# Pacing of the per-pair indirect gathers on the GpSimd queue of the fused GNN kernel

A Trainium2 kernel in raw Bass, reviewed for correctness before it was run.

## The reference

~~~python
import numpy as np
import jax
import jax.numpy as jnp
def _softmax(x, axis=-1):
    return jax.nn.softmax(x, axis=axis)
def _gelu(x):
    return jax.nn.gelu(x, approximate=True)
def _silu(x):
    return jax.nn.silu(x)
def _sigmoid(x):
    return jax.nn.sigmoid(x)
def _layernorm(x, axis=-1, eps=1e-05):
    m = jnp.mean(x, axis=axis, keepdims=True)
    v = jnp.var(x, axis=axis, keepdims=True)
    return (x - m) / jnp.sqrt(v + eps)
def _scatter_add(tgt, idx, src, axis=0):
    return tgt.at[idx].add(src)
def _segment_sum(src, seg, n):
    return jax.ops.segment_sum(src, seg, n)
kernel_name = 'mk_gnn_resnorm_d1_gnn_r8_6c7342'
def setup_inputs(seed: int=0):
    np.random.seed(seed)
    _w = jnp.asarray
    def _rec_inputs():
        import jax
        import jax.numpy as jnp
        _gk = jax.random.key(seed)
        x = -0.0005121 + 1.001 * jax.random.normal(jax.random.fold_in(_gk, 1), (12500, 64), jnp.float32)
        _s = jax.random.randint(jax.random.fold_in(_gk, 2), (100000,), 0, 12500, jnp.int32)
        _d = jax.random.randint(jax.random.fold_in(_gk, 3), (100000,), 0, 12500, jnp.int32)
        _loop = jnp.arange(12500, dtype=jnp.int32)
        src = jnp.concatenate([_s, _d, _loop])
        dst = jnp.concatenate([_d, _s, _loop])
        _o = jnp.argsort(dst, stable=True)
        src = src[_o]
        dst = dst[_o]
        edge_attr_32 = 0.000216709 + 1.00012 * jax.random.normal(jax.random.fold_in(_gk, 12), (212500, 32), jnp.float32)
        return (x, src, dst, edge_attr_32)
    x, src, dst, edge_attr_32 = _rec_inputs()
    def _L0_gnn_setup():
        import jax, jax.numpy as jnp
        import numpy as np
        N_NODES = 6250
        N_EDGES = 100000
        D_NODE = 64
        D_EDGE = 32
        D_HID = 128
        def _mlp(x, W1, b1, W2, b2):
            return jax.nn.relu(x @ W1 + b1) @ W2 + b2
        key = jax.random.key(seed)
        ks = jax.random.split(key, 12)
        inp = {'nodes': jax.random.normal(ks[0], (N_NODES, D_NODE), dtype=jnp.float32), 'row': jax.random.randint(ks[1], (N_EDGES,), 0, N_NODES, dtype=jnp.int32), 'col': jax.random.randint(ks[2], (N_EDGES,), 0, N_NODES, dtype=jnp.int32), 'edge_features': jax.random.normal(ks[3], (N_EDGES, D_EDGE), dtype=jnp.float32)}
        d_in_msg = 2 * D_NODE + D_EDGE
        inp['mW1'] = jax.random.normal(ks[4], (d_in_msg, D_HID), dtype=jnp.float32) / np.sqrt(d_in_msg)
        inp['mb1'] = jnp.zeros((D_HID,), dtype=jnp.float32)
        inp['mW2'] = jax.random.normal(ks[5], (D_HID, D_NODE), dtype=jnp.float32) / np.sqrt(D_HID)
        inp['mb2'] = jnp.zeros((D_NODE,), dtype=jnp.float32)
        d_in_upd = 2 * D_NODE
        inp['uW1'] = jax.random.normal(ks[6], (d_in_upd, D_HID), dtype=jnp.float32) / np.sqrt(d_in_upd)
        inp['ub1'] = jnp.zeros((D_HID,), dtype=jnp.float32)
        inp['uW2'] = jax.random.normal(ks[7], (D_HID, D_NODE), dtype=jnp.float32) / np.sqrt(D_HID)
        inp['ub2'] = jnp.zeros((D_NODE,), dtype=jnp.float32)
        return inp
    _L0_gnn_all = _L0_gnn_setup()
    _L0_gnn_in = {k: v for k, v in _L0_gnn_all.items() if k in ('mW1', 'mb1', 'mW2', 'mb2', 'uW1', 'ub1', 'uW2', 'ub2')}
    del _L0_gnn_all
    return {'x': x, 'src': src, 'dst': dst, 'edge_attr_32': edge_attr_32, 'L0_gnn_mW1': _L0_gnn_in['mW1'], 'L0_gnn_mb1': _L0_gnn_in['mb1'], 'L0_gnn_mW2': _L0_gnn_in['mW2'], 'L0_gnn_mb2': _L0_gnn_in['mb2'], 'L0_gnn_uW1': _L0_gnn_in['uW1'], 'L0_gnn_ub1': _L0_gnn_in['ub1'], 'L0_gnn_uW2': _L0_gnn_in['uW2'], 'L0_gnn_ub2': _L0_gnn_in['ub2']}
def reference(x, src, dst, edge_attr_32, L0_gnn_mW1, L0_gnn_mb1, L0_gnn_mW2, L0_gnn_mb2, L0_gnn_uW1, L0_gnn_ub1, L0_gnn_uW2, L0_gnn_ub2):
    import jax
    import jax.numpy as jnp
    def _L0_gnn_ref(nodes, row, col, edge_features, mW1, mb1, mW2, mb2, uW1, ub1, uW2, ub2):
        import jax, jax.numpy as jnp
        import numpy as np
        N_NODES = 6250
        N_EDGES = 100000
        D_NODE = 64
        D_EDGE = 32
        D_HID = 128
        def _mlp(x, W1, b1, W2, b2):
            return jax.nn.relu(x @ W1 + b1) @ W2 + b2
        msg_in = jnp.concatenate([nodes[row], nodes[col], edge_features], axis=-1)
        messages = _mlp(msg_in, mW1, mb1, mW2, mb2)
        aggregated = jax.ops.segment_sum(messages, col, num_segments=nodes.shape[0])
        upd_in = jnp.concatenate([nodes, aggregated], axis=-1)
        return _mlp(upd_in, uW1, ub1, uW2, ub2)
    x = _layernorm(x + _L0_gnn_ref(x, src, dst, edge_attr_32, L0_gnn_mW1, L0_gnn_mb1, L0_gnn_mW2, L0_gnn_mb2, L0_gnn_uW1, L0_gnn_ub1, L0_gnn_uW2, L0_gnn_ub2), axis=-1)
    return x
_drawn_inputs = setup_inputs
def setup_inputs(seed=0):
    import zlib
    import numpy as np
    out = dict(_drawn_inputs(seed))
    spreads = {'L0_gnn_mb1': (0.0, 0.1),
     'L0_gnn_mb2': (0.0, 0.1),
     'L0_gnn_ub1': (0.0, 0.437),
     'L0_gnn_ub2': (0.0, 0.358)}
    factors = {}
    for name, (base, spread) in spreads.items():
        noise = np.random.default_rng([zlib.crc32(name.encode()), seed]).standard_normal(out[name].shape)
        drawn = base * np.exp(spread * noise) if base else spread * noise
        out[name] = jnp.asarray(drawn.astype(out[name].dtype))
    for name, factor in factors.items():
        out[name] = (out[name] * factor).astype(out[name].dtype)
    return out
~~~

## The kernel before

This version passed the check below.

Parts that the change does not touch are left out, as marked.

~~~python
from contextlib import ExitStack
from itertools import count as count_up
import concourse.bass as bass
from concourse import mybir
F32 = mybir.dt.float32
I32 = mybir.dt.int32
U8 = mybir.dt.uint8
ALU = mybir.AluOpType
ACT = mybir.ActivationFunctionType
AX_X = mybir.AxisListType.X
P = 128
N, E = 12500, 212500
D, DE, H = 64, 32, 128
EPS = 1e-5
TILES = 4
GE = TILES * P
PT = 2 * TILES
PW = PT * P
NG = -(-E // GE)
PAIRS = -(-E // PW)
SLOTS = 4
ITERS = PAIRS // SLOTS
LAST_PAIR = PAIRS - 1
LAST_COUNT = E - LAST_PAIR * PW
TAIL = LAST_COUNT - GE
ET = -(-E // P)
WIN = P - DE
WMAX = N - WIN
NC = 256
NP = NC // 2
CHUNKS = N // NC
LAST = (N - CHUNKS * NC) // 2
LAG = 6
ENDS = CHUNKS + 1 - (ITERS - LAG)
TURN = 8
RING = TURN * NC
DEG = 96
BLOCKS = CHUNKS + 1
PLACE_MAX = N - 1 + CHUNKS * NC
XZ = (BLOCKS - 1) * 2 * NC + 2 * NC + N - CHUNKS * NC
HIGH = (1 << 14) - NC
NEAR_END = PAIRS - 3
XC = PT * P
XN = N // XC
XLAST = (N - XN * XC) // 4
XL = 2
TABLE = [(q, P if q < XN else XLAST) for q in range(XN + 1)]
RAW = 6
FIRST = RAW + 1
PREP = 3
TWOS = 10
DFIRST = 6 * SLOTS
SI, SR = LAST_PAIR // 3, 3
ZEROS_ACT = (1, 3)
ZEROS_DVE = (0, 2, 4, 5, 6)
Q_FITS = 7
Q_WEIGHTS = 8
Q_DST = 4
Q_PAIRS = 8
X_AFTER = {0: 3, 1: 4, 3: 5, 5: 6}
ONES = 100
UPD, Y, SQUARES, SCALE, STORE, PUT = 0, 1, 2, 3, 4, 5
STAGES = ((UPD,), (Y,), (SQUARES,), (SCALE, PUT))
EARLY = 16
COL_FROM = 11
COL_EVERY = 2
COL_TILE = PT - 1
COL_ACT = 60
COL_LOADS = (12, 16, 12, 12, 8)
COL_DVE = 32
COL_GROUP = 6
DVE_FROM = COL_ACT
assert sum(COL_LOADS) == COL_ACT and all(n % 4 == 0 for n in COL_LOADS)
WORD = 4
COL_MADE = 6
BASE = 16512 + NC * WORD
TAB = (PAIRS + 2) // 2
LAST_ROWS = TILES - 1
LAST_TILES = ((LAST_ROWS, P), (TILES, TAIL))
GR = H + 1
SUM_ROWS = -(-(N + P) // P) * P
# ... lines 82 to 87 left out
def gnn_kernel(nc, x, xT, srcT, dst, dstT, edgeT, mW1, mb1, mW2T, mb2, uW1, ub1, uW2, ub2, out):
    table_src = nc.dram_tensor("table_src", (N, H), F32, kind="Internal").ap()
    table_dst = nc.dram_tensor("table_dst", (N, H), F32, kind="Internal").ap()
    sums_d = nc.dram_tensor("sums_d", (SUM_ROWS, GR), F32, kind="Internal").ap()
    with ExitStack() as ctx:
        def sb(name, shape, dt=F32):
            return ctx.enter_context(nc.sbuf_tensor(name, shape, dt))
        def pb(name, shape):
            return ctx.enter_context(nc.psum_tensor(name, shape, F32))
        def sem(name):
            return ctx.enter_context(nc.semaphore(name))
# ... lines 99 to 230 left out
        gath_zero = sem("gath_zero")
        gathered = [sem(f"gathered{i}") for i in range(SLOTS)]
        last_made = sem("last_made")
        onehot_made = sem("onehot_made")
# ... lines 235 to 348 left out
        def gathers_of(p):
            return rows_of(p) if is_last(p) else PT - has_cols(p)
        def got(p):
            return 16 * sum(gathers_of(q) for q in range(RAW, p + 1) if q % SLOTS == p % SLOTS)
        def col_batches(p):
# ... lines 354 to 401 left out
            if p == COL_FROM:
                eng.wait_ge(cols_tabled, 6)
            if col_before(p) is not None:
                eng.wait_ge(pe_steps, steps_for_pre(col_before(p)))
            let(eng)
        def src_by_tile(p, j, m):
            return bass.IndirectOffsetOnAxis(ap=idx_all[0:m, p * PT + j:p * PT + j + 1], axis=0)
        HALVES = (slice(0, DFIRST * PT), slice(DFIRST * PT, NG * TILES))
        def free(c, slot):
            return c - slot if isinstance(c, int) else c
        def all_nodes(eng, node, looped=True):
            for c in range(1 if looped else CHUNKS):
                for k in range(UPD, STORE + 1):
                    node(c, k, NP)
            if looped:
                with eng.Fori(1, CHUNKS) as c:
                    for k in range(UPD, STORE + 1):
                        node(c, k, NP)
            for k in range(UPD, STORE + 1):
                node(CHUNKS, k, LAST)
        def tiles(eng, tile):
            tile(0, P)
            with eng.Fori(1, ET - 1) as t:
                tile(t, P)
            tile(ET - 1, E - (ET - 1) * P)
        def blocks(eng, part):
            part(0, P)
            with eng.Fori(1, N // P) as b:
                part(b, P)
            part(N // P, N % P)
        def stored(eng, phase):
            for k in range(SLOTS):
                eng.wait_ge(rows_stored[phase][k], 16 * sum(q % SLOTS == k for q, _ in TABLE))
        def blocks_of(i):
            return slice(i * XL * XC // NC, min((i + 1) * XL * XC // NC, BLOCKS))
        def load_x(eng, i):
            at = slice(i * XL * XC, min((i + 1) * XL * XC, N))
            c, count = at.start // NC, at.stop - at.start
            if count % NC:
                eng.dma_start(xz[0:D, chunk(c, count)], xT[:, at]).then_inc(x_in[i], 16)
            else:
                by_block = xT[:, at].rearrange("p (c w) -> p c w", w=NC)
                eng.dma_start(xz_by[0:D, c:c + count // NC, NC:2 * NC], by_block).then_inc(x_in[i], 16)
        def store_rows(eng, phase, q, m):
            eng.wait_ge(rows_out[phase], q + 1)
            if m == P:
                to = (table_src, table_dst)[phase][q * XC:(q + 1) * XC, :].rearrange("(c p j) h -> p c (j h)", p=P, j=2)
                of = rows[phase][:, q % SLOTS, :].rearrange("p (c w) -> p c w", w=2 * H)
            else:
                to = (table_src, table_dst)[phase][q * XC:q * XC + 4 * m, :].rearrange("(p j) h -> p (j h)", j=4)
                of = rows[phase][0:m, q % SLOTS, 0:4 * H]
            eng.dma_start(to, of).then_inc(rows_stored[phase][q % SLOTS], 16)
        @block.sync
        def _(sp):
            def load_dst(half):
                at = HALVES[half]
                sp.dma_start(dst_i[:, at], dstT[:, at]).then_inc(dst_in[half], 16)
            def load_pair(p, it, k):
                count = count_of(p)
                after(sp, pe_steps, steps_for_pre(p - SLOTS))
                sp.dma_start(lhs[WIN:P, k, 0:count], edgeT[:, cols(p * PW, count)]).then_inc(edge_in[k], 16)
                here = dst[cols(p * PW, count)].rearrange("(a n) -> a n", a=1)
                sp.dma_start(dst_t[0:WIN, k, 0:count], here.broadcast_to([WIN, count])).then_inc(dst_b_in[k], 16)
            def load_two(p, it, k):
                count = count_of(p) + count_of(p + 1)
                sp.wait_ge(pe_steps, steps_for_pre(p + 1 - SLOTS))
                to = lhs[WIN:P, k:k + 2, :].rearrange("p s n -> p (s n)")[:, 0:count]
                sp.dma_start(to, edgeT[:, cols(p * PW, count)]).then_inc(edge_two_in[k // 2], 16)
                here = dst[cols(p * PW, count)].rearrange("(a n) -> a n", a=1)
                to = dst_t[0:WIN, k:k + 2, :].rearrange("p s n -> p (s n)")[:, 0:count]
                sp.dma_start(to, here.broadcast_to([WIN, count])).then_inc(dst_two_in[k // 2], 16)
            win_regs = []
            def load_window(p, it, k):
                if isinstance(p, int) and SLOTS <= p < SLOTS + PREP:
                    sp.wait_ge(first_wins, 1)
                elif not (isinstance(p, int) and p < SLOTS):
                    sp.wait_ge(pe_steps, steps_for_window(p - SLOTS))
                if p < SLOTS:
                    start = sp.value_load(start_i[0:1, cols(p, 1)], min_val=0, max_val=WMAX)
                else:
                    if k == 0:
                        regs = [sp.alloc_register(f"start{p + i}") for i in range(SLOTS)]
                        sp.load(regs, start_i[0:1, p:p + SLOTS])
                        win_regs.extend(regs)
                    start = sp.snap(win_regs.pop(0), donate=True, min_val=0, max_val=WMAX)
                sp.dma_start(xwin[0:D, k, :], xT[:, bass.ds(start, WIN)]).then_inc(win_in[k], 16)
            sp.dma_start(idx_all[:, 0:FIRST * PT], srcT[:, 0:FIRST * PT]).then_inc(idx_first_in, 16)
            load_x(sp, 0)
            load_x(sp, 1)
            whole = SI // 16 * 16
            by_three = dst[0:SI * SR * PW].rearrange("(p r n) -> p r n", p=SI, r=SR)
            sp.dma_start(dst_s[0:whole, :, :], by_three[0:whole, :, :]).then_inc(stats_in, 16)
            sp.dma_start(dst_s[whole:SI, :, :], by_three[whole:SI, :, :]).then_inc(stats_in, 16)
            sp.dma_start(dst_x[:, :], dst[E - LAST_COUNT:E].rearrange("(a n) -> a n", a=1)).then_inc(stats_in, 16)
            for q, m in TABLE:
                store_rows(sp, 0, q, m)
                if q == Q_DST:
                    load_dst(0)
                    sp.dma_start(w_dst[0:D, :], mW1[D:2 * D, :]).then_inc(w_dst_in, 16)
                    sp.dma_start(w_dst[D:D + 1, :], mb1).then_inc(w_dst_in, 16)
                if q == Q_PAIRS:
                    sp.wait_ge(starts_ready, 1)
                    for p in range(PREP):
                        load_window(p, 0, p)
                    for p in range(PREP):
                        load_pair(p, 0, p)
                    load_window(PREP, 0, PREP)
                    sp.dma_start(idx_all[:, FIRST * PT:EARLY * PT], srcT[:, FIRST * PT:EARLY * PT]).then_inc(idx_rest_in, 16)
            sp.wait_ge(consts, 1)
            sp.wait_ge(xdeg_zero_act, len(ZEROS_ACT))
            sp.wait_ge(xdeg_zero_dve, len(ZEROS_DVE) + 1)
            by_ones = ones[0:1, :].rearrange("p (a n) -> p a n", a=1).broadcast_to([1, BLOCKS, P])
            for half in range(NC // P):
                sp.dma_start(xz_by[D:D + 1, :, NC + half * P:NC + (half + 1) * P], by_ones).then_inc(ones_in, 16)
            sp.wait_ge(fits_ready, 1)
            fit = sp.value_load(fits[0:1, 0:1], min_val=0, max_val=1)
            def step(it, k):
                if isinstance(it, int) and (it, k) == (0, 1):
                    load_dst(1)
                if (it, k) == (0, 2):
                    sp.dma_start(idx_all[:, EARLY * PT:], srcT[:, EARLY * PT:PAIRS * PT]).then_inc(idx_last_in, 16)
                if pair(it, k, -SLOTS):
                    load_window(*pair(it, k, -SLOTS))
                later = pair(it, k, -PREP)
                if later and later[0] < TWOS:
                    load_pair(*later)
                elif later and later[0] % 2 == 0:
                    load_two(*later)
            with sp.If(fit == 1):
                stored(sp, 0)
                pairs(sp, step, lambda *chunk: None, lambda i: None)
                for i in range(ENDS):
                    sp.wait_ge(out_stored[i], 16 if i else 16 * (ITERS - LAG + 1))
            with sp.Else():
                for p in range(PREP):
                    sp.wait_ge(edge_in[p], 16)
                    sp.wait_ge(dst_b_in[p], 16)
                    sp.wait_ge(win_in[p], 16)
                sp.wait_ge(win_in[PREP], 16)
                sp.wait_ge(idx_rest_in, 16)
                sp.wait_ge(onehot_made, 2)
                sp.wait_ge(lhs_made, 2)
                sp.dma_start(mb1b, mb1.broadcast_to([P, H])).then_inc(mb1_in, 16)
                sp.wait_ge(g_zero, 1)
                sp.dma_start(sums_d.rearrange("(r p) g -> p r g", p=P),
                             g_new.rearrange("p (a g) -> p a g", a=1).broadcast_to([P, SUM_ROWS // P, GR])).then_inc(g_cleared, 16)
                def load(t, m):
                    if isinstance(t, int) and t == 0:
                        sp.wait_ge(idx_first_in, 16)
                        for r in range(RAW):
                            sp.wait_ge(raw_got[r], 16 * PT)
                    after(sp, g_put, t * 16)
                    let(sp)
                    sp.dma_start(g_isrc[0:m, :], srcT[0:m, cols(t, 1)], allow_slow_non_contiguous=True).then_inc(g_isrc_in, 16)
                    sp.dma_start(g_idst[0:m, :], dstT[0:m, cols(t, 1)], allow_slow_non_contiguous=True).then_inc(g_idst_in, 16)
                    sp.dma_start(g_e[:, 0:m], edgeT[:, cols(t * P, m)]).then_inc(g_e_in, 16)
                tiles(sp, load)
                sp.wait_ge(g_put, 16 * ET)
                def back(b, m):
                    after(sp, g_turn, b)
                    sp.dma_start(g_old[0:m, :], sums_d[cols(b * P, m), :]).then_inc(g_back, 16)
                blocks(sp, back)
                sp.wait_ge(out_stored[0], 16 * (CHUNKS + 1))
        @block.gpsimd
        def _(pool):
            def then(n, ins):
                ins.then_inc(consts, 1)
                pool.wait_ge(consts, n)
            then(1, nc.gpsimd.memset(ones[:, :], 1.0))
            then(2, nc.gpsimd.memset(ident[:, :], 1.0))
            then(3, nc.gpsimd.affine_select(out=ident[:, :], in_=ident[:, :], compare_op=ALU.is_equal, fill=0.0, base=0,
                                            pattern=[[-1, P]], channel_multiplier=1))
            then(4, nc.gpsimd.iota(iota[:, :], [[1, WIN]], base=0, channel_multiplier=0,
                                   allow_small_or_imprecise_dtypes=True))
            then(5, nc.gpsimd.iota(bound[:, :], [[NC // SLOTS, PAIRS]], base=NC * (2 - LAG), channel_multiplier=0,
                                   allow_small_or_imprecise_dtypes=True))
            then(6, nc.gpsimd.memset(mb2c[:, 0:DEG], 0.0))
            then(7, nc.gpsimd.memset(eps[:, :], EPS))
            then(8, nc.gpsimd.memset(xwin[D:D + 1, :, :], 1.0))
            then(9, nc.gpsimd.iota(lane[:, :], [[0, 1]], base=0, channel_multiplier=1,
                                   allow_small_or_imprecise_dtypes=True))
            then(10, nc.gpsimd.iota(upper[:, :], [[NC // SLOTS, PAIRS]], base=NC * (TURN - LAG) - WIN - NC * (SLOTS - 1) // SLOTS,
                                   channel_multiplier=0, allow_small_or_imprecise_dtypes=True))
            then(11, nc.gpsimd.memset(bound[:, NEAR_END:PAIRS], float(NC * CHUNKS)))
            pool.wait_ge(idx_first_in, 16)
            for r in range(RAW):
                for j in range(PT):
                    pool.indirect_dma_start(raw(r, j), None, x, src_by_tile(r, j, P)).then_inc(raw_got[r], 16)
            pool.wait_ge(fits_ready, 1)
            fit = pool.value_load(fits[0:1, 0:1], min_val=0, max_val=1)
            stored(pool, 0)
            def step(it, k):
                p, it, k = pair(it, k)
                if is_raw(p):
                    return
                if p >= RAW + SLOTS:
                    pool.wait_ge(hsum_made, p - SLOTS + 1)
                if p == EARLY:
                    pool.wait_ge(idx_last_in, 16)
                if p > RAW:
                    pool.wait_ge(gathered[(k - 1) % SLOTS], got(p - 1))
                let(pool)
                for j, m in tiles_of(p)[0:gathers_of(p)]:
                    pool.indirect_dma_start(gath[0:m, k, j * H:(j + 1) * H], None, table_src, src_by_tile(p, j, m)).then_inc(gathered[k], 16)
            with pool.If(fit == 1):
                pool.wait_ge(idx_rest_in, 16)
                pairs(pool, step, lambda *chunk: None, lambda i: None)
            with pool.Else():
                stored(pool, 1)
                pool.wait_ge(lhs_made, 2)
                for p in range(PREP):
                    pool.wait_ge(edge_in[p], 16)
                    pool.wait_ge(dst_b_in[p], 16)
                nc.gpsimd.memset(g_less, 1.0).then_inc(memsets, 1)
                pool.wait_ge(memsets, 1)
                nc.gpsimd.affine_select(out=g_less, in_=g_less, compare_op=ALU.is_gt, fill=0.0, base=0,
                                        pattern=[[-1, P]], channel_multiplier=1).then_inc(g_consts, 1)
                nc.gpsimd.iota(g_spare, [[0, 1]], base=N, channel_multiplier=1,
                               allow_small_or_imprecise_dtypes=True).then_inc(g_consts, 1)
                pool.wait_ge(g_cleared, 16)
                def tile(t, m):
                    pool.wait_ge(g_isrc_in, t * 16 + 16)
                    pool.wait_ge(g_idst_in, t * 16 + 16)
                    after(pool, g_put, t * 16)
                    let(pool)
                    for got, table, ix, done in ((g_src, table_src, g_isrc, g_src_got), (g_dst, table_dst, g_idst, g_dst_got),
                                                 (g_old, sums_d, g_idst, g_old_got)):
                        pool.indirect_dma_start(got[0:m, :], None, table,
                                                bass.IndirectOffsetOnAxis(ap=ix[0:m, :], axis=0)).then_inc(done, 16)
                    pool.wait_ge(g_done, t + 1)
                    let(pool)
                    pool.indirect_dma_start(sums_d, bass.IndirectOffsetOnAxis(ap=g_iout[0:m, :], axis=0),
                                            g_new[0:m, :], None).then_inc(g_put, 16)
                tiles(pool, tile)
        @block.tensor
        def _(pe):
            pe.wait_ge(weights_in, 16)
            def window(p, it, k):
                pe.wait_ge(win_in[k], it * 16 + 16)
                pe.wait_ge(edge_w_in, 16)
                if not (isinstance(p, int) and p < PREP):
                    pe.wait_ge(rhs_made, p - 1)
                return nc.tensor.matmul(win(p, k), xwin[:, k, :], w_dst[:, :], start=True, stop=True)
            def turn_raw(p):
                pe.wait_ge(raw_got[p], 16 * PT)
                after(pe, hid_made, p - 1)
                for j in range(PT):
                    mm = nc.tensor.transpose(ps_pre[p % 2][0:D, j * P:(j + 1) * P], raw(p, j), ident[:, :])
                mm.then_inc(raw_turned, 1)
            zeroed = {i: (xdeg_zero_act, n + 1) for n, i in enumerate(ZEROS_ACT)}
            zeroed |= {i: (xdeg_zero_dve, n + 2) for n, i in enumerate(ZEROS_DVE)}
            def make_rows(phase, q, m):
                kk, w = ((P, w_src), (D, w_dst))[phase]
                pe.wait_ge(x_in[q // XL], 16)
                pe.wait_ge(*zeroed[q // XL])
                after(pe, rows_out[phase], q - 1)
                for j in range(PT if m == P else 4):
                    at = spot(q * XC + j // 2 * NC) + j % 2 if m == P else spot(q * XC) + j
                    of = slice(at, at - j % 2 + NC, 2) if m == P else slice(at, at - j + 4 * m, 4)
                    mm = nc.tensor.matmul(ps_pre[q % 2][0:m, j * H:(j + 1) * H], xz[0:kk, of], w[0:kk, :], start=True, stop=True)
                mm.then_inc(rows_made, 1)
            for q, m in TABLE:
                make_rows(0, q, m)
                if q == Q_FITS:
                    pe.wait_ge(bad_made, 2)
                    pe.wait_ge(starts_made, 1)
                    nc.tensor.matmul(ps_sum[0][0:1, PAIRS:PAIRS + 1], bad[:, :], ones[0:SI, 0:1], start=True, stop=False)
                    nc.tensor.matmul(ps_sum[0][0:1, PAIRS:PAIRS + 1], bad_x[:, :], ones[0:1, 0:1], start=False, stop=True)
                    nc.tensor.matmul(ps_sum[0][:, 0:SI * SR], ones[0:SI, :], spread[:, :, :].rearrange("p i k -> p (i k)"),
                                     start=True, stop=True)
                    nc.tensor.matmul(ps_sum[0][:, SI * SR:PAIRS], ones[0:1, :], low_x[:, :],
                                     start=True, stop=True).then_inc(bad_summed, 1)
                if q == Q_WEIGHTS:
                    pe.wait_ge(node_w_in, 16 * 7)
                    nc.tensor.matmul(ps_node[:, 0:H], mw2t[:, :], uw1b[:, :], start=True, stop=True)
                    nc.tensor.matmul(ps_node[0:DEG + 1, H:2 * H], mb2c[:, :], uw1b[:, :], start=True, stop=True).then_inc(node_w, 1)
            pe.wait_ge(fits_ready, 1)
            fit = pe.value_load(fits[0:1, 0:1], min_val=0, max_val=1)
            def pre(p, it, k):
                to = ps_pre[k % 2]
                pe.wait_ge(lhs_made, p + 1)
                edges_here(pe, p, it, k)
                pe.wait_ge(rhs_made, p + 1)
                if is_raw(p):
                    pe.wait_ge(raw_copied, p + 1)
                    pe.wait_ge(raw_zero, 1)
                    for j in range(PT):
                        nc.tensor.matmul(to[:, j * H:(j + 1) * H], lhs[:, k, j * P:(j + 1) * P], rhs[:, k, :], start=True, stop=False)
                        mm = nc.tensor.matmul(to[:, j * H:(j + 1) * H], raw_t[:, j * P:(j + 1) * P], w_src[:, :], start=False, stop=True)
                    mm.then_inc(raw_pre, 1)
                    return
                pe.wait_ge(hsum_made, p - 1)
                for j, m in tiles_of(p):
                    by_cols = has_cols(p) and (j == col_tile(p) or j == TILES and is_last(p))
                    mm = nc.tensor.matmul(to[0:m, j * H:(j + 1) * H], lhs[:, k, j * P:j * P + m], rhs[:, k, :], start=True,
                                          stop=not by_cols)
                    if by_cols:
                        if j == col_tile(p):
                            pe.wait_ge(cols_act, col_batches(p) + is_last(p))
                            pe.wait_ge(cols_dve, 2 * col_batches(p))
                        of = col_x[:, k if j == col_tile(p) else PAIRS % SLOTS, 0:m]
                        mm = nc.tensor.matmul(to[0:m, j * H:(j + 1) * H], of, w_src[0:D, :], start=False, stop=True)
                return mm
            def summing(p, it, k):
                bank = ps_sum[k % 2]
                pe.wait_ge(hid_made, p + 1)
                if is_last(p):
                    pe.wait_ge(last_made, len(LAST_TILES))
                pe.wait_ge(onehot_made, p + 1)
                after(pe, added, 2 * (p - 1))
                pe.wait_ge(rhs_made, min(p + SLOTS, PAIRS) if isinstance(p, int) else p + SLOTS)
                for j, m in tiles_of(p):
                    nc.tensor.matmul(bank[:, 0:WIN], hid[0:m, k, j * H:(j + 1) * H], hot(k, j, m),
                                     start=(j == 0), stop=(m == TAIL or j == PT - 1))
                return nc.tensor.matmul(bank[:, P:P + WIN], deg[0:WIN, k:k + 1].broadcast_to([WIN, P]), ident[0:WIN, 0:WIN],
                                        start=True, stop=True)
            def step(it, k):
                before = pair(it, k, 1)
                if it * SLOTS + k == COL_MADE + 1:
                    pe.wait_ge(cols_listed, 2)
                    for half in range(2):
                        ins = nc.tensor.transpose(ps_node[0:TAB, half * P:(half + 1) * P], col_f[:, half * TAB:(half + 1) * TAB], ident[:, :])
                    ins.then_inc(cols_turned, 1)
                if before and is_raw(before[0]) and before[0] > 0:
                    turn_raw(before[0])
                if pair(it, k, 2):
                    done = summing(*pair(it, k, 2))
                if before and is_raw(before[0]):
                    pre(*before)
                if pair(it, k, -1) and not is_raw(pair(it, k, -1)[0]):
                    done = pre(*pair(it, k, -1))
                if pair(it, k, -PREP):
                    done = window(*pair(it, k, -PREP))
                done.then_inc(pe_steps, 1)
            def tail(i):
                if i in (0, 2):
                    summing(*pair(ITERS, 0, 2 - i // 2)).then_inc(pe_steps, 1)
            def node(c, k, m, i=0, general=False):
                bank = ps_ends[i]
                if k == UPD:
                    if general:
                        pe.wait_ge(g_copied, 2 * (N // P + 1))
                    else:
                        done = {CHUNKS - 1: NEAR_END, CHUNKS: PAIRS}[c] if isinstance(c, int) and c >= CHUNKS - 1 else (c + (LAG - 1)) * SLOTS
                        pe.wait_ge(added, 2 * done)
                        if i:
                            pe.wait_ge(hsum_made, PAIRS - 1)
                    after(pe, yout_made, free(c, i))
                    if isinstance(c, int) or not general:
                        pe.wait_ge(node_w_out, 2)
                    at = chunk(c, 2 * m)
                    ring = None if general else cols(c * NC % RING, 2 * m)
                    sums, degs = (xz[:, sums_of(c, 2 * m)], xz[DEG:DEG + 1, at]) if general else (agg[:, ring], deg_sum[:, ring])
                    nc.tensor.matmul(bank[:, 0:2 * m], w_agg[:, :], sums, start=True, stop=False)
                    if not general and c > 0 and c % TURN == 0:
                        over = slice(RING, RING + WIN)
                        nc.tensor.matmul(bank[:, 0:WIN], w_agg[:, :], agg[:, over], start=False, stop=False)
                        nc.tensor.matmul(bank[:, 0:WIN], w_x[DEG:DEG + 1, :], deg_sum[:, over], start=False, stop=False)
                    nc.tensor.matmul(bank[:, 0:2 * m], w_x[DEG:DEG + 1, :], degs, start=False, stop=False)
                    nc.tensor.matmul(bank[:, 0:2 * m], w_x[0:D, :], xz[0:D, at], start=False, stop=True).then_inc(upd_pre, 1)
                if k == Y:
                    if c == 0:
                        pe.wait_ge(centred, 2)
                        pe.wait_ge(ones_in, 32)
                    pe.wait_ge(upd_made, c + 1)
                    of = xz[0:D + 1, chunk(c, 2 * m)].rearrange("p (n j) -> p n j", j=2)
                    for j in range(2):
                        to = bank[0:m, 2 * P + j * D:2 * P + (j + 1) * D]
                        nc.tensor.matmul(to, upd[:, i, j:2 * m:2], uw2[:, :], start=True, stop=False)
                        mm = nc.tensor.matmul(to, of[:, :, j], cent[:, :], start=False, stop=True)
                    mm.then_inc(y_pre, 1)
            with pe.If(fit == 1):
                pe.wait_ge(rows_out[0], len(TABLE))
                turn_raw(0)
                pe.wait_ge(w_dst_in, 32)
                for p in range(PREP):
                    mm = window(p, 0, p)
                mm.then_inc(first_wins, 1)
                pairs(pe, step, node, tail)
            with pe.Else():
                pe.wait_ge(rows_out[0], len(TABLE))
                pe.wait_ge(w_dst_in, 32)
                for q, m in TABLE:
                    make_rows(1, q, m)
                def tile(t, m):
                    pe.wait_ge(g_e_in, t * 16 + 16)
                    pe.wait_ge(g_col, t + 1)
                    nc.tensor.matmul(ps_pre[0][0:m, 0:H], g_e[:, 0:m], g_w, start=True, stop=True)
                    nc.tensor.transpose(ps_turn[0][0:m, 0:m], g_col_b[0:m, 0:m], ident[0:m, 0:m]).then_inc(g_mm, 1)
                    pe.wait_ge(g_ready, t + 1)
                    nc.tensor.matmul(ps_sum[0][0:m, 0:GR], g_same[0:m, 0:m], g_h[0:m, :], start=True, stop=True).then_inc(g_comb, 1)
                tiles(pe, tile)
                def part(b, m):
                    pe.wait_ge(g_back, b * 16 + 16)
                    after(pe, g_copied, 2 * b)
                    nc.tensor.transpose(ps_turn[0][:, 0:m], g_old[0:m, 0:H], ident[0:m, 0:m])
                    nc.tensor.transpose(ps_turn[1][0:DEG + 1, 0:m], g_old[0:m, GR - DEG - 1:GR], ident[0:m, 0:m]).then_inc(g_turn, 1)
                blocks(pe, part)
                all_nodes(pe, lambda c, k, m: node(c, k, m, 0, True), looped=False)
        @block.scalar
        def _(act):
# ... lines 803 to 929 left out
        def _(dve):
# ... lines 931 to 1015 left out
            def add_gathered(p, it, k):
                if isinstance(p, int) and p == RAW:
                    dve.wait_ge(hsum_made, RAW)
                dve.wait_ge(pe_steps, steps_for_pre(p))
                dve.wait_ge(gathered[k], got(p))
                if first_cols(p):
                    dve.wait_ge(gath_zero, zeroed_before(p))
# ... lines 1023 to 1133 left out
            with dve.Else():
# ... lines 1135 to 1150 left out
                def tile(t, m):
# ... lines 1152 to 1163 left out
                    then(nc.vector.tensor_tensor(g_iout[0:m, :], g_to[0:m, :], g_dcol[0:m, :], ALU.add), 7)
                    for got in (g_src_got, g_dst_got, g_old_got):
                        dve.wait_ge(got, t * 16 + 16)
                    then(nc.vector.tensor_tensor(g_h[0:m, 0:H], g_src[0:m, :], g_dst[0:m, :], ALU.add), 8)
                    then(nc.vector.tensor_tensor(g_h[0:m, 0:H], g_h[0:m, 0:H], ps_pre[0][0:m, 0:H], ALU.add), 9)
# ... lines 1169 to 1174 left out
def kernel(**inputs):
# ... lines 1176 to 1191 left out
    for name, a in zip(names, laid):
        a = _np.ascontiguousarray(a)
        arrays[f"in_{name}_dram"] = a
        args.append(nc.dram_tensor(f"in_{name}_dram", a.shape, _mybir.dt.from_np(a.dtype), kind="ExternalInput").ap())
    args.append(nc.dram_tensor("out_0_dram", (N, D), F32, kind="ExternalOutput").ap())
# ... lines 1197 to 1200 left out
~~~

## The change

The GpSimd engine fetches source-node rows from `table_src` one edge pair at a time, with seven or eight indirect DMAs for each pair but the last, into one of four slots of `gath`. A wait on the previous pair's `gathered` semaphore keeps the queue from running far ahead. The change loosens that pacing by one DMA's worth, so the next pair's descriptors are generated while one gather of the previous pair is still in flight. The consumer's own waits stay as they were, so the result should not change and the gap between pairs should shrink.

~~~diff
--- before.py
+++ after.py
@@ -598,9 +598,9 @@
                     pool.wait_ge(hsum_made, p - SLOTS + 1)
                 if p == EARLY:
                     pool.wait_ge(idx_last_in, 16)
                 if p > RAW:
-                    pool.wait_ge(gathered[(k - 1) % SLOTS], got(p - 1))
+                    pool.wait_ge(gathered[(k - 1) % SLOTS], got(p - 1) - 16)
                 let(pool)
                 for j, m in tiles_of(p)[0:gathers_of(p)]:
                     pool.indirect_dma_start(gath[0:m, k, j * H:(j + 1) * H], None, table_src, src_by_tile(p, j, m)).then_inc(gathered[k], 16)
             with pool.If(fit == 1):
~~~

## The check

The check is the build for the chip, then a run in the instruction-level simulator with its race detector on. The run must end, and the outputs must be finite and agree with the reference within bounds. The ways it can end:

A. it passes
B. a data race: two accesses to the same memory (SBUF, PSUM or DRAM) that nothing orders, a PSUM bank conflict among them
C. a semaphore race: a wait that different increments can meet, or an increment or clear that is not ordered with a wait and can change what the wait sees
D. deadlock or hang: instructions wait on each other for ever, whether the build finds the cycle, the simulator stops, or the run times out
E. NaN or inf turns up in an output or on the way
F. wrong values: finite, but they differ from the reference by more than the check allows
G. a read of memory that was never written or still holds another tile's data, or an access out of bounds
H. the build refuses the kernel: no space, an operand or instruction that the hardware rules do not allow, or a check of the builder such as low-precision accumulation
I. the chip stops the program with an error

## The review, before the run

The edit touches one wait: `pool.wait_ge(gathered[(k - 1) % SLOTS], got(p - 1) - 16)`. Two questions follow. Did any data rely on the old value, and is the new value well defined on that semaphore?

**Data in `gath`.** The writers that this wait paces are the indirect DMAs into `gath[0:m, k, ...]`; their reader is `add_gathered` on VectorE. Read-after-write is covered by `dve.wait_ge(gathered[k], got(p))`, which keeps the full count. Reuse of a slot is covered by `pool.wait_ge(hsum_made, p - SLOTS + 1)`, since pair p waits until pair p-4 has been summed. The first use of each slot (p = 6 to 9) needs no such wait. Neither order went through the edited line. Safe.

**`table_src` and `idx_all`.** Table reads follow `stored(pool, 0)`. Index reads follow `idx_first_in`, `idx_rest_in` and, at `EARLY`, `idx_last_in`. These are unchanged and safe.

**Reuse of `gathered[k]` between pairs.** Pair p+4 increments the same semaphore as pair p. It is issued only after `hsum_made` shows pair p consumed, and that followed the full `got(p)`. The VectorE wait therefore still sees every issued increment and no later one. Safe.

**Queue depth.** At most one leftover gather and eight new ones are now in flight. The start of the kernel already issues RAW*PT = 48 gathers with no wait between them. No space concern arises.

**Deadlock.** The new threshold is lower than one that was reached before, and it is never negative because every awaited pair has at least seven gathers. No hang. Shapes, dtypes, numerics and the general `Else` path are untouched.

**The value of the wait.** This is the doubtful place. For p = 7, `got(6)` is 8 * 16 = 128 on `gathered[2]`, and the old wait for 128 needed all eight DMAs. The new wait is for 112, while all eight DMAs have been issued with `.then_inc(gathered[k], 16)` and nothing orders their completions. Any seven of the eight can bring the count to 112.

For p = 12, slot 3 holds pair 7 (eight gathers) and pair 11 (seven, if it is the first pair with a column tile). `got(11)` is then 240 and the wait is 224. Pair 7's 128 is settled, so six of seven unordered gathers must supply the remaining 96.

The same holds at each of the 201 waits for p = 7 to 207.

Issuing all of them from GpSimd does not fix the order. The Trainium skill's "DMA: Bandwidth & Descriptors" page says that a DMA's sixteen engines finish independently. It also says that a partial value on a semaphore shared by DMAs in flight does not tell which data has landed. On the chip, 112 may even be a mix of +1 posts from all eight gathers.

The surrounding code follows the strict rule wherever its waits are shown. `raw_got[r]` is awaited at `16 * PT`, `w_dst_in` at 32 and `node_w_in` at `16 * 7`. The index loads use three semaphores, `idx_first_in`, `idx_rest_in` and `idx_last_in`, although one queue issues them in order. `rows_stored` and `edge_in` are kept per slot. The edited line is the only visible wait that stops inside a group of concurrent DMA increments.

No data depends on which seven land, so values would still be right. A detector that checks semaphores rather than data would nevertheless see a wait that different increments can meet. The first such wait is at p = 7 on `gathered[2]`.

The remaining route to a pass is a detector that treats DMAs of one GpSimd queue as completing in issue order. The 112 would then belong to the seventh gather alone, and nothing else breaks.

Least trust: `got(p - 1) - 16`.

Chances: A 0.20, B 0.04, C 0.71, D 0.01, E 0.01, F 0.01, G 0.01, H 0.01, I 0.00.

Forecast: C

## The result

The version failed with a semaphore race.

~~~text
SemaphoreRace: Pool (I-1639) waits for semaphore $182 gathered2 >= 112, which can be met by Pool (I-1616) (incremented it to 16), Pool (I-1619) (incremented it to 32), Pool (I-1622) (incremented it to 48), Pool (I-1625) (incremented it to 64), Pool (I-1628) (incremented it to 80), Pool (I-1631) (incremented it to 96), Pool (I-1634) (incremented it to 112) and also by Pool (I-1619) (incremented it to 32), Pool (I-1622) (incremented it to 48), Pool (I-1625) (incremented it to 64), Pool (I-1628) (incremented it to 80), Pool (I-1631) (incremented it to 96), Pool (I-1634) (incremented it to 112), Pool (I-1637) (incremented it to 128): on hardware the wait may pass after either.
~~~

## The repair

A later version passed the same check. Against the failing version:

~~~diff
--- before.py
+++ after.py
@@ -592,22 +592,23 @@
             stored(pool, 0)
             def step(it, k):
                 p, it, k = pair(it, k)
                 if is_raw(p):
                     return
                 if p >= RAW + SLOTS:
                     pool.wait_ge(hsum_made, p - SLOTS + 1)
                 if p == EARLY:
                     pool.wait_ge(idx_last_in, 16)
-                if p > RAW:
-                    pool.wait_ge(gathered[(k - 1) % SLOTS], got(p - 1) - 16)
                 let(pool)
-                for j, m in tiles_of(p)[0:gathers_of(p)]:
+                for n, (j, m) in enumerate(tiles_of(p)[0:gathers_of(p)]):
+                    if n == 1 and p > RAW:
+                        pool.wait_ge(gathered[(k - 1) % SLOTS], got(p - 1))
+                        let(pool)
                     pool.indirect_dma_start(gath[0:m, k, j * H:(j + 1) * H], None, table_src, src_by_tile(p, j, m)).then_inc(gathered[k], 16)
             with pool.If(fit == 1):
                 pool.wait_ge(idx_rest_in, 16)
                 pairs(pool, step, lambda *chunk: None, lambda i: None)
             with pool.Else():
                 stored(pool, 1)
                 pool.wait_ge(lhs_made, 2)
                 for p in range(PREP):
                     pool.wait_ge(edge_in[p], 16)
~~~

## Why

**The fault.** The cause is the threshold in `pool.wait_ge(gathered[(k - 1) % SLOTS], got(p - 1) - 16)`. Every gather of a pair ends in `.then_inc(gathered[k], 16)`, and all gathers of a pair are issued one after another with no wait between them. A threshold 16 short of their total names no particular set of completed gathers.

**The arithmetic of the message.** The guard `if p > RAW` makes p = 7 the first trip that waits. There the index `(k - 1) % SLOTS` gives 2, the slot of pair 6. Pair 6 is the first pair counted in `got`, and it has eight gathers, so `got(6)` is 8 * 16 = 128 and the wait asks for 112. The message names `gathered2 >= 112`, which agrees.

It lists eight distinct increments. The first set runs from I-1616 to I-1634, seven of them, and leaves out I-1637. The second set runs from I-1619 to I-1637, also seven, and leaves out I-1616. Each set is worth 7 * 16 = 112. In the simulated run the increments took the semaphore to 16, 32 and so on up to 128, but nothing in the code orders the eight completions. The wait could therefore pass with either end of the list missing. Other choices of seven give 112 as well; the tool prints two.

The expression has the same defect on later trips, since it is always 16 short of the total of a group that may still be in flight. The run reports only this instance.

**The repair.** The line that removes the fault is `pool.wait_ge(gathered[(k - 1) % SLOTS], got(p - 1))`. The threshold is again the sum of every increment issued so far on that semaphore, so the wait can be met in only one way: all of them have landed. The next pair on the same slot cannot add early, because the same queue issues its gathers after this wait, and they also come behind `pool.wait_ge(hsum_made, p - SLOTS + 1)` and VectorE's `dve.wait_ge(gathered[k], got(p))`. This is a cure and not a silencing, since the ambiguous count no longer exists.

Moving the wait into the loop under `n == 1` is not what cures it. The version before the change had the full threshold ahead of the loop and passed. The move provides overlap in another way: the first gather of pair p can be issued before pair p-1 has finished. That early gather increments `gathered[k]`, a different semaphore from the one waited on, so it cannot help meet the wait. From p = 10 on its slot of `gath` is still protected by the `hsum_made` wait, which stays ahead of the loop; pairs 7 to 9 are the first gathers into their slots.

The `enumerate` only supplies `n`. The second `let(pool)` repeats the call that followed the old wait; its definition is left out above, so its part cannot be judged. Dropping `- 16` alone gives back the version that passed.

**Not settled.** No run shows whether the eight gathers ever complete out of issue order on hardware, or whether either form of overlap saves time.

## On a chip

On a chip the wait could pass with 16 of pair 6's 128 counts still missing, and which ones are missing is not fixed, because the Trainium skill's page "DMA: Bandwidth & Descriptors" says a DMA's engines finish independently and a partial count does not tell which data landed. By the code shown, that would change only when the next gathers are issued and no values: VectorE still waits for the full `got(p)`, and slot reuse still goes through `hsum_made`. No hardware run is shown.

## The review in hindsight

The review forecast the right letter and the exact place: p = 7 on `gathered[2]`, 112 against 128. The deciding step was "Any seven of the eight can bring the count to 112", reached by putting numbers into `got(6)` and asking which increments could make up the threshold. It separated that from the data question, where it rightly found full waits on the consumer's side, and so did not pass the change merely because the values stay correct.

It has one real flaw. Under queue depth it says "At most one leftover gather and eight new ones are now in flight". Later it says that 112 may on the chip be "a mix of +1 posts from all eight gathers". By that second statement the 16 missing posts can be spread over all eight, so as many as eight gathers of the earlier pair could be unfinished. The first claim fails even if each gather's 16 arrives at once: the edited waits of earlier trips may also have left a gather of pairs p-2 and p-3 unfinished, and `hsum_made` vouches only for pairs up to p-4. The verdict did not depend on it, because the review's remark about the 48 unpaced gathers at the start covers a deeper queue too.

## What to carry to other kernels

When a wait's threshold is lowered, list every increment that can land on that semaphore before the wait passes and ask whether more than one subset can reach the new value. For DMAs in flight together, only the total of all their increments names a definite event; a partial count is ambiguous even when one queue issued them all and no data depends on it. If overlap is wanted, one course is to keep the full threshold and move the wait later among the new work; check then at least that the work issued early increments another semaphore, that its buffer is already free, that its inputs have landed, and that nothing else relied on the wait's old place.
